# A change to a kernel

A Trainium2 kernel in Tile. Each change is traced through the code before it is run; then its result is given, and at the end why.

## The inputs

From the reference program:

~~~python
kernel_name = 'mk_adj_preln_d2_adj_512_dbc679'
def setup_inputs(seed: int = 0):
    np.random.seed(seed)
    _w = jnp.asarray
    def _rec_inputs():
        import jax
        import jax.numpy as jnp
        _gk = jax.random.key(seed)
        x = -0.0002928 + 1 * jax.random.normal(jax.random.fold_in(_gk, 1), (4096, 512), jnp.float32)
        _a = jax.random.bernoulli(jax.random.fold_in(_gk, 2), 0.0078125, (4096, 4096))
        _a = jnp.logical_or(_a, jnp.swapaxes(_a, -1, -2))
        _a = jnp.logical_or(_a, jnp.eye(4096, dtype=bool))
        _af = _a.astype(jnp.float32)
        _af = _af * jax.random.uniform(jax.random.fold_in(_gk, 3), (4096, 4096), jnp.float32, 0.05, 5.41998)
        adj = _af
        return x, adj
    x, adj = _rec_inputs()
    def _L0_gnn_setup():
        import jax, jax.numpy as jnp
        import numpy as np
        N = 8192
        D = 512
        key = jax.random.key(seed)
        ks = jax.random.split(key, 6)
        s = 1.0 / np.sqrt(D)
        return {'x': jax.random.normal(ks[0], (N, D), jnp.float32), 'spatial_encoding': jax.random.normal(ks[1], (N, N), jnp.float32), 'edge_encoding': jax.random.normal(ks[2], (N, N), jnp.float32), 'Wq': jax.random.normal(ks[3], (D, D), jnp.float32) * s, 'bq': jnp.zeros((D,), jnp.float32), 'Wk': jax.random.normal(ks[4], (D, D), jnp.float32) * s, 'bk': jnp.zeros((D,), jnp.float32), 'Wv': jax.random.normal(ks[5], (D, D), jnp.float32) * s, 'bv': jnp.zeros((D,), jnp.float32)}
    _L0_gnn_all = _L0_gnn_setup()
    _L0_gnn_in = {k: v for k, v in _L0_gnn_all.items() if k in ('Wq', 'bq', 'Wk', 'bk', 'Wv', 'bv', )}
    del _L0_gnn_all
    def _L1_gnn_setup():
        import jax, jax.numpy as jnp
        import numpy as np
        N, IN_DIM, OUT_DIM, NHEAD = (4096, 512, 64, 8)
        LK_ALPHA = 0.2
        EPS = 1e-06
        NEG_FILL = -32768.0
        key = jax.random.key(seed)
        kx, kw, ka1, ka2, kg = jax.random.split(key, 5)
        x = jax.random.normal(kx, (N, IN_DIM), dtype=jnp.float32)
        lim_w = 1.414 * np.sqrt(6.0 / (IN_DIM + OUT_DIM * NHEAD))
        W = jax.random.uniform(kw, (IN_DIM, OUT_DIM * NHEAD), minval=-lim_w, maxval=lim_w, dtype=jnp.float32)
        lim_a = 1.414 * np.sqrt(6.0 / (OUT_DIM + NHEAD))
        a1 = jax.random.uniform(ka1, (OUT_DIM, NHEAD), minval=-lim_a, maxval=lim_a, dtype=jnp.float32)
        a2 = jax.random.uniform(ka2, (OUT_DIM, NHEAD), minval=-lim_a, maxval=lim_a, dtype=jnp.float32)
        adj = (jax.random.uniform(kg, (N, N)) < 0.05).astype(jnp.float32)
        adj = jnp.maximum(adj, jnp.eye(N, dtype=jnp.float32))
        graph = adj
        mask = adj.astype(bool)
        a_ln = jnp.ones((OUT_DIM,), dtype=jnp.float32)
        b_ln = jnp.zeros((OUT_DIM,), dtype=jnp.float32)
        return {'x': x, 'graph': graph, 'mask': mask, 'W': W, 'a1': a1, 'a2': a2, 'a_ln': a_ln, 'b_ln': b_ln}
    _L1_gnn_all = _L1_gnn_setup()
    _L1_gnn_in = {k: v for k, v in _L1_gnn_all.items() if k in ('W', 'a1', 'a2', 'a_ln', 'b_ln', )}
    del _L1_gnn_all
    return {
        "x": x,
        "adj": adj,
        "L0_gnn_Wq": _L0_gnn_in["Wq"],
        "L0_gnn_bq": _L0_gnn_in["bq"],
        "L0_gnn_Wk": _L0_gnn_in["Wk"],
        "L0_gnn_bk": _L0_gnn_in["bk"],
        "L0_gnn_Wv": _L0_gnn_in["Wv"],
        "L0_gnn_bv": _L0_gnn_in["bv"],
        "L1_gnn_W": _L1_gnn_in["W"],
        "L1_gnn_a1": _L1_gnn_in["a1"],
        "L1_gnn_a2": _L1_gnn_in["a2"],
        "L1_gnn_a_ln": _L1_gnn_in["a_ln"],
        "L1_gnn_b_ln": _L1_gnn_in["b_ln"],
    }
~~~

## The kernel

This version passes the check below. Parts that the changes do not touch are left out, as marked.

~~~python
import math
from contextlib import ExitStack
import concourse.bass as bass
import concourse.tile as tile
from concourse import mybir
from concourse.bass import ts
from concourse.masks import make_identity
from concourse._compat import with_exitstack
F32 = mybir.dt.float32
BF16 = mybir.dt.bfloat16
AF = mybir.ActivationFunctionType
ALU = mybir.AluOpType
AX = mybir.AxisListType
PSUM = bass.MemoryType.PSUM
DRAM = bass.MemoryType.DRAM
P = 128
N = 4096
D = 512
NH = 8
HD = 64
NB = N // P
SB = 4
NS = NB // SB
KC = D // P
NC = N // 512
LN_EPS = 1e-5
STD_EPS = 1e-6
SLOPE = 0.2
NEG_FILL = -32768.0
LOWEST = -3.0e38
GC = 512
NI = N // GC
HG = 4
HF = HD - 1
# ... lines 35 to 68 left out
def fast_path(
# ... lines 70 to 80 left out
    w1: bass.AP,
    a1T: bass.AP,
    a2T: bass.AP,
    a_ln: bass.AP,
    b_ln: bass.AP,
    out: bass.AP,
):
    nc = tc.nc
    seq = tc.keep_in_program_order
    const = ctx.enter_context(tc.tile_pool(name="const", bufs=1))
    dram = ctx.enter_context(tc.tile_pool(name="dram", bufs=1, space=DRAM))
    ident = const.tile([P, P], F32, name="ident")
    make_identity(nc, ident)
    ident_b = const.tile([P, P], BF16, name="ident_b")
    nc.vector.tensor_copy(ident_b, ident)
    mhalf = const.tile([P, NH], F32, name="mhalf")
    nc.vector.memset(mhalf, -0.5)
    at2m = const.tile([P, NB, NH], F32, name="at2m")
    HB = HD + 1
    back = const.tile([P, 2, HB], F32, name="back")
# ... lines 101 to 106 left out
    q_d = dram.tile([NI, P, KC, GC], F32, name="q_d")
    x1_d = dram.tile([N, D], F32, name="x1_d")
    gT_d = dram.tile([NB, P, N], F32, name="gT_d")
    nT_d = dram.tile([NB, P, N], BF16, name="nT_d")
    z2_d = dram.tile([P, 2, N], BF16, name="z2_d")
    z1_d = dram.tile([P, 2, N], BF16, name="z1_d")
    nX_d = dram.tile([NB, P, D], F32, name="nX_d")
    own_d = dram.tile([N, D], F32, name="own_d")
    u4_d = dram.tile([NB, NH, P], F32, name="u4_d")
    def rsqrt(pool, v, shape, name):
        r = pool.tile(shape, F32, name=f"{name}r", tag=f"{name}r", bufs=2)
        w = pool.tile(shape, F32, name=f"{name}w", tag=f"{name}w", bufs=2)
        seq(nc.gpsimd.tensor_tensor(r, v, mhalf[:, 0 : shape[1]], ALU.pow))
        seq(nc.vector.tensor_mul(w, r, r))
        seq(nc.vector.tensor_mul(w, w, v))
        seq(nc.vector.tensor_scalar(w, w, -0.5, 1.5, ALU.mult, ALU.add))
        seq(nc.vector.tensor_mul(r, r, w))
        return r
    def layernorm_stats(pool, rows, name):
        st = pool.tile([P, SB, 6], F32, name=f"{name}st", tag=f"{name}st", bufs=2)
        mv = pool.tile([P, SB, 2], F32, name=f"{name}mv", tag=f"{name}mv", bufs=2)
        for b in range(SB):
            seq(nc.vector.bn_stats(st[:, b, :], rows[b]))
            seq(nc.vector.bn_aggr(mv[:, b, :], st[:, b, :]))
# ... lines 131 to 136 stand in the diff
        with tc.tile_pool(name="proj_c", bufs=1) as pc, tc.tile_pool(
            name="proj", bufs=2
        ) as work, tc.tile_pool(name="proj_ps", bufs=2, space=PSUM) as psum:
            wv_sb = pc.tile([P, KC, D], F32, name="wv_sb")
            a_sb = pc.tile([P, KC, D], F32, name="a_sb")
            c_sb = pc.tile([P, KC], F32, name="c_sb")
            bq_sb = pc.tile([P, KC], F32, name="bq_sb")
            bv_sb = pc.tile([P, D], F32, name="bv_sb")
            def load_x(sb):
                xt = work.tile([P, SB, D], F32, name="xt", tag="xt", bufs=2)
# ... lines 147 to 150 left out
            def hidden(sb, xt):
                mv, rstd = layernorm_stats(work, [xt[:, b, :] for b in range(SB)], "h")
                for b in range(SB):
                    seq(nc.vector.tensor_scalar(
                        xt[:, b, :], xt[:, b, :], mv[:, b, 0:1], rstd[:, b : b + 1],
                        ALU.subtract, ALU.mult,
                    ))
                for k in range(KC):
                    pt = psum.tile([P, 512], F32, name="pt", tag="pt", bufs=2)
                    for b in range(SB):
                        nc.tensor.transpose(pt[:, ts(b, P)], xt[:, b, ts(k, P)], ident)
                    nc.scalar.activation(hT[:, k, ts(sb, GC)], pt, AF.Relu)
            def values_of(sb):
                for b in range(SB):
                    pv = psum.tile([P, 512], F32, name="pv", tag="mm", bufs=4)
# ... lines 166 to 171 left out
            half_scale = 0.5 / math.sqrt(D)
            def queries(sb):
                qs = work.tile([P, KC, GC], F32, name="qs", tag="qs", bufs=2)
                for o in range(KC):
                    pq = psum.tile([P, 512], F32, name="pq", tag="mm", bufs=4)
                    for k in range(KC):
                        nc.tensor.matmul(
                            pq, a_sb[:, k, ts(o, P)], hT[:, k, ts(sb, GC)],
                            start=k == 0, stop=k == KC - 1,
                        )
                    nc.vector.tensor_scalar(
                        qs[:, o, :], pq, c_sb[:, o : o + 1], half_scale, ALU.add, ALU.mult
# ... lines 184 to 187 left out
            nc.scalar.dma_start(out=bv_sb, in_=bv[None, :].to_broadcast([P, D]))
            nc.scalar.dma_start(out=bq_sb, in_=bq.rearrange("(k p) -> p k", p=P))
            with tc.tile_pool(name="proj_a", bufs=1) as pa:
                turned = {}
                for name, w in (("q", wqT), ("k", wkT)):
                    raw = pa.tile([P, KC, D], F32, name="raw", tag="raw", bufs=1)
                    nc.scalar.dma_start(out=raw, in_=w.rearrange("(k p) o -> p k o", p=P))
                    turned[name] = pa.tile([P, KC, D], F32, name=f"w{name}_t")
                    for o in range(KC):
                        pt = psum.tile([P, 512], F32, name="pw", tag="pt", bufs=2)
                        for k in range(KC):
                            nc.tensor.transpose(pt[:, ts(k, P)], raw[:, k, ts(o, P)], ident)
                        nc.scalar.copy(turned[name][:, o, :], pt)
                for k in range(KC):
                    pa_ps = psum.tile([P, 512], F32, name="pa", tag="mm", bufs=4)
# ... lines 203 to 207 left out
                    nc.scalar.copy(a_sb[:, k, :], pa_ps)
                for e in range(KC):
                    pcb = psum.tile([P, 1], F32, name="pcb", tag="mm", bufs=4)
# ... lines 211 to 215 left out
                    nc.vector.tensor_copy(c_sb[:, e : e + 1], pcb)
            for sb in range(NS):
                if sb + 1 < NS:
                    xts[sb + 1] = load_x(sb + 1)
                hidden(sb, xts.pop(sb))
                values_of(sb)
                queries(sb)
# ... lines 223 to 280 stand in the diff
                nc.sync.dma_start(
                    out=ag, in_=adj[ts(ic, GC), ts(jt, P)].rearrange("(b p) c -> p b c", p=P)
                )
                raws[s] = ag
            def load_chunk(ic):
                queries_of[ic] = []
                for k in range(KC):
                    qt = work.tile([P, GC], F32, name="qt", tag="qt", bufs=5)
                    nc.sync.dma_start(out=qt, in_=q_d[ic, :, k, :])
                    queries_of[ic].append(qt)
            def load_residual(ic):
                rows_of[ic] = []
                for b in range(SB):
                    x1 = work.tile([P, D], F32, name="x1", tag="x1", bufs=4)
                    nc.sync.dma_start(out=x1, in_=x[ts(ic * SB + b, P), :])
                    rows_of[ic].append(x1)
            def swap(s):
                ic, jt = TILES[s]
                ag = raws.pop(s)
                pt = psum.tile([P, SB, P], F32, name="pt", tag="pt", bufs=1)
                for b in range(SB):
                    seq(nc.tensor.transpose(pt[:, b, :], ag[:, b, :], ident))
                aT = work.tile([P, GC], F32, name="aT", tag="aT", bufs=3)
                seq(nc.scalar.copy(aT, pt.rearrange("p b i -> p (b i)")))
                ng = work.tile([P, GC], BF16, name="ng", tag="ng", bufs=2)
                seq(nc.vector.tensor_scalar(ng, aT, 0.0, NEG_BIG, ALU.is_equal, ALU.mult))
                gs = work.tile([P, GC], F32, name="gs", tag="gs", bufs=2)
                seq(nc.vector.scalar_tensor_tensor(gs, ng, G_MASKED / NEG_BIG, aT, ALU.mult, ALU.add))
                nc.sync.dma_start(out=nT_d[jt, :, ts(ic, GC)], in_=ng)
                nc.sync.dma_start(out=gT_d[jt, :, ts(ic, GC)], in_=gs)
                turned[s] = aT
            def scores(s):
                ic, jt = TILES[s]
                ps = psum.tile([P, GC], F32, name="ps", tag="ps", bufs=2)
# ... lines 315 to 318 left out
                p = work.tile([P, GC], F32, name="p", tag="p", bufs=3)
                seq(nc.vector.tensor_add(p, turned.pop(s), ps))
                seq(nc.scalar.activation(p, p, AF.Exp, scale=2.0))
                if jt == 0:
                    totals[ic] = work.tile([P, GC], F32, name="total", tag="total", bufs=2)
# ... lines 324 to 327 left out
            def weighted(s):
                ic, jt = TILES[s]
                if jt == 0:
                    sums[ic] = [
                        psum.tile([P, D], F32, name=f"acc{b}", tag=f"acc{b}", bufs=1)
                        for b in range(SB)
                    ]
                p = probs.pop(s)
                for b in range(SB):
# ... lines 337 to 346 stand in the diff
                        pt4[:, b : b + 1], total[:, ts(b, P)], ones, start=True, stop=True
                    ))
                rinv = work.tile([P, SB], F32, name="rinv", tag="rinv", bufs=2)
                seq(nc.vector.reciprocal(rinv, pt4))
                seq(nc.vector.tensor_tensor(low0, low0, pt4, ALU.min))
                seq(nc.vector.tensor_tensor(high0, high0, pt4, ALU.max))
                x1s = rows_of.pop(ic)
                accs = sums.pop(ic)
                for b in range(SB):
                    seq(nc.vector.scalar_tensor_tensor(
# ... lines 357 to 484 stand in the diff
            load_residual(0)
# ... lines 486 to 492 stand in the diff
                    ic, jt = TILES[s]
                    if s + 2 < n_tiles:
                        swap(s + 2)
                    if s + 1 < n_tiles:
                        if TILES[s + 1][1] == 0:
                            load_chunk(TILES[s + 1][0])
                        scores(s + 1)
                    weighted(s)
                for f in later.pop(s, []):
                    f()
                if s < n_tiles and jt == NB - 1:
                    chunk_end(s, ic)
                if s + 1 < n_tiles and jt == 28 and ic + 1 < NI:
                    load_residual(ic + 1)
    gat = ctx.enter_context(tc.tile_pool(name="gat", bufs=1))
    nX = []
    gate = gat.tile([P, 1], F32, name="gate")
    with tc.tile_pool(name="ga", bufs=2) as work, tc.tile_pool(name="ga_ps", bufs=2, space=PSUM) as psum:
        JB = 4
        STEPS = [(ic, hg, jt) for ic in range(NI) for hg in range(NH // HG) for jt in range(NB)]
        n_steps = len(STEPS)
        loads, logits, zs, groups = {}, {}, {}, {}
# ... lines 515 to 529 stand in the diff
            rows = slice(ic * GC, (ic + 1) * GC)
            return rows, slice(hg * HG * HD, (hg + 1) * HG * HD)
        def open_group(n):
            ic, hg, _ = STEPS[n]
            z1 = work.tile([P, GC], BF16, name="z1", tag="z1", bufs=2)
            nc.sync.dma_start(out=z1, in_=z1_d[:, hg, ts(ic, GC)])
            u4 = work.tile([P, 2, GC], F32, name="u4", tag="u4", bufs=2)
            for e in range(2):
                nc.sync.dma_start(
                    out=u4[:, e, :].rearrange("p (b i) -> p b i", i=P),
                    in_=u4_d[ic * SB : (ic + 1) * SB, hg * HG + 2 + e, :]
                    .unsqueeze(0).to_broadcast([P, SB, P]),
# ... lines 542 to 549 left out
        def load_rows(n):
            ic, hg, _ = STEPS[n]
            for name, src in (("xi", x1_d), ("own", own_d)):
                t = work.tile([P, 2, SB, 2 * HD], F32, name=name, tag=name, bufs=1)
                for f, ap in enumerate(pair_rows(src, ic, hg)):
                    nc.sync.dma_start(out=t[:, f], in_=ap)
                groups[ic, hg][name] = t
        def z_sums(n):
            ic, hg, jt = STEPS[n]
            _, ng, z2 = loads[n // JB]
            pair = [None, None]
            for hf in (1, 0):
                pair[hf] = psum.tile([P, 2, GC], F32, name="d", tag="d", bufs=3)
            for hh in (2, 3, 0, 1):
                rows = slice(32 * hh, 32 * hh + 6)
                seq(nc.tensor.matmul(
                    pair[hh // 2][:, hh % 2, :], z2[rows, ts(jt % JB, P)],
                    groups[ic, hg]["z1"][rows, :], start=True, stop=False,
                ))
            for hh in (2, 3, 0, 1):
                seq(nc.tensor.matmul(
                    pair[hh // 2][:, hh % 2, :], ident_b, ng[:, jt % JB, :], start=False, stop=True
                ))
            zs[n] = pair
        def relu(n):
            t = work.tile([P, HG, GC], F32, name="t", tag="t", bufs=5)
            seq(nc.scalar.activation(t[:, 0:2, :], zs[n][0], AF.Relu, scale=4.0))
            logits[n] = t
        def leaky(n):
            ic, hg, jt = STEPS[n]
            t, pair, u4 = logits[n], zs.pop(n), groups[ic, hg]["u4"]
# ... lines 581 to 595 left out
        def values(n):
            ic, hg, jt = STEPS[n]
            grp = groups[ic, hg]
            if jt == 0:
                grp["acc"] = [
                    psum.tile([P, GC], F32, name=f"acc{hf}", tag=f"acc{hf}", bufs=1) for hf in range(2)
# ... lines 602 to 609 left out
        def finish(n, ic, hg):
# ... lines 611 to 614 left out
            def copies():
                for hf in range(2):
                    seq(nc.scalar.copy(ob[:, hf, :], grp["acc"][hf]))
            def to_rows(hf):
                pt = psum.tile([P, 2, GC], F32, name="pt1", tag="d", bufs=3)
                for b in range(SB):
                    col = (b % 2) * 2 * HB
                    seq(nc.tensor.matmul(
                        pt[:, b // 2, col : col + 2 * HB], ob[:, hf, ts(b, P)],
                        back.rearrange("p e c -> p (e c)"), start=True, stop=True,
                    ))
                grp["pt"] = pt[:, :, 0 : 4 * HB].rearrange("p k (q c) -> p k q c", c=HB)
            def divide(hf):
                v = grp.pop("pt")
                rinv = work.tile([P, 2, 4], F32, name="rinv1", tag="rinv1", bufs=2)
                seq(nc.vector.reciprocal(rinv, v[:, :, :, HD]))
                seq(nc.vector.tensor_tensor(low, low, v[:, :, :, HD], ALU.min))
                seq(nc.vector.tensor_tensor(high, high, v[:, :, :, HD], ALU.max))
                seq(nc.vector.tensor_mul(
                    y[:, hf].rearrange("p (k q) e -> p k q e", k=2), v[:, :, :, 0:HD],
                    rinv.unsqueeze(3).to_broadcast([P, 2, 4, HD]),
# ... lines 636 to 638 left out
            def add_own():
                seq(nc.vector.tensor_add(
                    flat(y), flat(y), grp["own"].rearrange("p f b d -> p (f b d)")
                ))
            def minus(hf):
                seq(nc.scalar.activation(e[:, hf], y[:, hf], AF.Relu, scale=-1.0))
            def exps(hf):
                seq(nc.scalar.activation(e[:, hf], e[:, hf], AF.Exp, scale=-1.0))
            def elu():
                seq(nc.vector.scalar_tensor_tensor(flat(e), flat(e), -1.0, flat(y), ALU.add, ALU.max))
            def close():
# ... lines 650 to 652 left out
                for f, ap in enumerate(pair_rows(out, ic, hg)):
# ... lines 654 to 658 left out
                (1, "mid", lambda: to_rows(0)), (1, "end", lambda: divide(0)),
                (2, "mid", lambda: to_rows(1)), (2, "end", lambda: divide(1)),
                (4, "top", add_own),
                (4, "end", lambda: minus(0)), (5, "end", lambda: minus(1)),
                (6, "end", lambda: exps(0)), (7, "end", lambda: exps(1)),
                (9, "top", elu), (10, "top", close),
            ):
# ... lines 666 to 686 stand in the diff
                open_group(n + 4)
            extra(n, "top")
            if 0 <= n - 3 < n_steps:
                values(n - 3)
                if n % JB == 2:
                    loads.pop((n - 3) // JB)
                if STEPS[n - 3][2] == NB - 1:
                    finish(n, *STEPS[n - 3][:2])
# ... lines 695 to 700 stand in the diff
                leaky(n)
            if n + 1 < n_steps:
                z_sums(n + 1)
                relu(n + 1)
            extra(n, "end")
        ends = work.tile([P, 4], F32, name="ends", tag="ends", bufs=1)
        nc.vector.tensor_reduce(ends[:, 0:1], low0, AX.X, ALU.min)
        nc.vector.tensor_reduce(ends[:, 1:2], low, AX.XY, ALU.min)
        nc.vector.tensor_reduce(ends[:, 2:3], high0, AX.X, ALU.max)
        nc.vector.tensor_reduce(ends[:, 3:4], high, AX.XY, ALU.max)
# ... lines 711 to 714 left out
        pl = psum.tile([4, P], F32, name="pl", tag="d", bufs=3)
        nc.tensor.transpose(pl, good, ident)
        worst = work.tile([4, 1], F32, name="worst", tag="worst", bufs=1)
        nc.vector.tensor_reduce(worst, pl, AX.X, ALU.min)
        pf = psum.tile([1, 4], F32, name="pf", tag="d", bufs=3)
        nc.tensor.transpose(pf, worst, ident[:4, :4])
        every = work.tile([1, 1], F32, name="every", tag="every", bufs=1)
        nc.vector.tensor_reduce(every, pf, AX.X, ALU.min)
        nc.vector.tensor_scalar(flag, every, 0.5, None, ALU.is_lt)
@with_exitstack
def general_path(
# ... lines 726 to 735 left out
    w1: bass.AP,
    a1T: bass.AP,
    a2T: bass.AP,
    a_ln: bass.AP,
    b_ln: bass.AP,
    out: bass.AP,
):
    nc = tc.nc
    const = ctx.enter_context(tc.tile_pool(name="const", bufs=1))
    dram = ctx.enter_context(tc.tile_pool(name="dram", bufs=1, space=DRAM))
    ident = const.tile([P, P], F32, name="ident")
    make_identity(nc, ident)
    q_d = dram.tile([NB, P, KC, P], F32, name="q_d")
    x1_d = dram.tile([N, D], F32, name="x1_d")
    def relu_layernorm_T(src, sb, work, psum):
        xt = work.tile([P, SB, D], F32, name="xt", tag="xt", bufs=2)
        nc.sync.dma_start(out=xt, in_=src[ts(sb, SB * P), :].rearrange("(c p) d -> p c d", p=P))
        st = work.tile([P, SB, 6], F32, name="st", tag="st", bufs=2)
        mv = work.tile([P, SB, 2], F32, name="mv", tag="mv", bufs=2)
# ... lines 755 to 758 left out
        rstd = work.tile([P, SB], F32, name="rstd", tag="rstd", bufs=2)
# ... lines 760 to 773 left out
    with tc.tile_pool(name="kv", bufs=1) as kv:
        kT = kv.tile([P, KC, N], F32, name="kT")
        v = kv.tile([P, NB, D], F32, name="v")
        with tc.tile_pool(name="proj_c", bufs=1) as pc, tc.tile_pool(
            name="proj", bufs=2
        ) as work, tc.tile_pool(name="proj_ps", bufs=2, space=PSUM) as psum:
# ... lines 780 to 820 left out
        with tc.tile_pool(name="attn", bufs=2) as work, tc.tile_pool(
            name="attn_ps", bufs=2, space=PSUM
        ) as psum:
# ... lines 824 to 828 left out
                xi = work.tile([P, D], F32, name="xi", tag="xi", bufs=3)
# ... lines 830 to 846 left out
            def weighted_values(i, s, xi, total):
# ... lines 848 to 856 left out
                last = None
                for g in range(NC):
# ... lines 859 to 868 left out
                    last = pT
# ... lines 870 to 884 left out
    gat = ctx.enter_context(tc.tile_pool(name="gat", bufs=1))
    nX = gat.tile([P, NB, D], F32, name="nX")
    at1 = gat.tile([P, NB, NH], F32, name="at1")
    at1s = gat.tile([P, NB, NH], F32, name="at1s")
    rows = gat.tile([3 * NH, N], BF16, name="rows")
    sel = gat.tile([3 * NH, NH, P], BF16, name="sel")
    with tc.tile_pool(name="gat_c", bufs=1) as pc, tc.tile_pool(name="gat_w", bufs=2) as work, tc.tile_pool(
        name="gat_ps", bufs=2, space=PSUM
    ) as psum:
        w1_sb = pc.tile([P, KC, D], F32, name="w1_sb")
# ... lines 895 to 897 left out
        aln_sb = pc.tile([P, HD], F32, name="aln_sb")
        bln_sb = pc.tile([P, HD], F32, name="bln_sb")
        for t, a in ((a1_sb, a1T), (a2_sb, a2T), (aln_sb, a_ln), (bln_sb, b_ln)):
            nc.scalar.dma_start(out=t, in_=a[None, :].to_broadcast(list(t.shape)))
        ident_b = pc.tile([P, P], BF16, name="ident_b")
# ... lines 903 to 909 left out
        def over_heads(t):
            return t.unsqueeze(1).to_broadcast([P, NH, HD])
        def over_dims(t):
            return t.unsqueeze(2).to_broadcast([P, NH, HD])
        for sb in range(NS):
            hT = relu_layernorm_T(x1_d, sb, work, psum)
            pr = psum.tile([3 * NH, SB * P], F32, name="pr", tag="pr", bufs=2)
            for c in range(SB):
# ... lines 918 to 924 left out
                mv = work.tile([P, NH, 2], F32, name="mv1", tag="mv1", bufs=2)
# ... lines 926 to 929 left out
                rstd = work.tile([P, NH], F32, name="rstd1", tag="rstd1", bufs=2)
# ... lines 931 to 939 left out
                for a, to in ((a1_sb, at1[:, b, :]), (a2_sb, at2)):
                    prod = work.tile([P, D], F32, name="prod", tag="prod", bufs=3)
                    nc.gpsimd.tensor_mul(prod, y, a)
                    nc.vector.tensor_reduce(to, heads(prod), AX.X, ALU.add)
                parts = work.tile([P, 3, NH], BF16, name="parts", tag="parts", bufs=2)
# ... lines 945 to 953 left out
    with tc.tile_pool(name="ga", bufs=2) as work, tc.tile_pool(name="ga_ps", bufs=2, space=PSUM) as psum:
# ... lines 955 to 1006 left out
        for n, (i, h) in enumerate(ITEMS):
# ... lines 1008 to 1026 left out
            last = None
            for g in range(NC):
# ... lines 1029 to 1037 left out
                last = pT
# ... lines 1039 to 1046 left out
_SHAPE = (N, D)
def kernel(**inputs):
# ... lines 1049 to 1069 left out
    for name, v in laid.items():
        v = np.ascontiguousarray(v)
        arrays[f"in_{name}_dram"] = v
        args.append(
            nc.dram_tensor(f"in_{name}_dram", v.shape, mybir.dt.from_np(v.dtype), kind="ExternalInput").ap()
        )
    args.append(nc.dram_tensor("out_dram", _SHAPE, F32, kind="ExternalOutput").ap())
# ... lines 1077 to 1080 left out
~~~

## The check

Each version is built for the chip and then run in the instruction-level simulator with its race detector on. The run must end, and the outputs must be finite and agree with the reference within bounds. A version can fail by a data race, a semaphore race, a deadlock, NaN or inf, wrong values, a read of memory that it has not written, or a refusal by the build. The simulator fills memory that was never written with NaN and refuses most reads of bytes that still belong to an earlier tile. Tile gives a tile its slot at its first write; tiles of one tag take their slots in the order in which the code first writes them, while other ready work may be reordered; a deadlock over slots is found when the kernel is built.

## Change 1, to the kernel above

~~~diff
--- before.py
+++ after.py
@@ -131,6 +131,165 @@
         v = pool.tile([P, SB], F32, name=f"{name}v", tag=f"{name}v", bufs=2)
         seq(nc.vector.tensor_scalar_add(v, mv[:, :, 1], LN_EPS))
         return mv, rsqrt(pool, v, [P, SB], name)
+    def row_maker(pool, small, later):
+        w1_sb = pool.tile([P, KC, D], F32, name="w1_sb", tag="w1", bufs=1)
+        nc.scalar.dma_start(out=w1_sb, in_=w1.rearrange("(k p) o -> p k o", p=P))
+        aa = [pool.tile([P, NH, HD], F32, name=f"a{e}_sb", tag=f"a{e}", bufs=1) for e in (1, 2)]
+        aln_sb = pool.tile([P, HD], F32, name="aln_sb", tag="aln", bufs=1)
+        bln_sb = pool.tile([P, HD], F32, name="bln_sb", tag="bln", bufs=1)
+        for t, a in ((aa[0], a1T), (aa[1], a2T)):
+            nc.scalar.dma_start(
+                out=t.rearrange("p h e -> p (h e)"), in_=a[None, :].to_broadcast([P, D])
+            )
+        for t, a in ((aln_sb, a_ln), (bln_sb, b_ln)):
+            nc.scalar.dma_start(out=t, in_=a[None, :].to_broadcast([P, HD]))
+        def over_heads(t):
+            return t.unsqueeze(1).to_broadcast([P, NH, HD])
+        def over_dims(t):
+            return t.unsqueeze(2).to_broadcast([P, NH, HD])
+        at_b = pool.tile([P, 2, NH], F32, name="at_b", tag="at_b", bufs=1)
+        sq0 = pool.tile([P, NH, HD], F32, name="sq0", tag="prod", bufs=1)
+        for e in range(2):
+            nc.vector.tensor_scalar_mul(aa[e], aa[e], SLOPE)
+            nc.vector.tensor_mul(sq0, aa[e], over_heads(bln_sb))
+            nc.vector.tensor_reduce(at_b[:, e, :], sq0, AX.X, ALU.add)
+            nc.vector.tensor_mul(aa[e], aa[e], over_heads(aln_sb))
+        bln2_sb = pool.tile([P, HD], F32, name="bln2_sb", tag="bln2", bufs=1)
+        nc.vector.tensor_scalar_mul(bln2_sb, bln_sb, 2.0)
+        coef = pool.tile([P, 2, 2, 2], F32, name="coef", tag="coef", bufs=1)
+        nc.vector.memset(coef[:, :, 0, :], 1.0)
+        nc.vector.memset(coef[:, :, 1, :], 5.0)
+        parts2 = []
+        for e in range(2):
+            pp = pool.tile([P, 4, HG, 32], BF16, name=f"parts{e}", tag=f"parts{e}", bufs=1)
+            nc.vector.memset(pp, 0.0)
+            nc.vector.memset(pp[:, 0:2, :, 3:6], 1.0)
+            nc.vector.memset(pp[:, 2:4, :, 0:3], 1.0)
+            parts2.append(pp)
+        def make_ready(ic, x1s, first, gap):
+            at = pool.tile([P, SB, 2, NH], F32, name="at", tag="at", bufs=2)
+            state = {}
+            def stats():
+                state["ln"] = layernorm_stats(pool, x1s, "l")
+            def norm(b):
+                mv, rstd = state["ln"]
+                xn = pool.tile([P, D], F32, name="xn", tag="xn", bufs=1)
+                seq(nc.vector.tensor_scalar(
+                    xn, x1s[b], mv[:, b, 0:1], rstd[:, b : b + 1], ALU.subtract, ALU.mult
+                ))
+                state["xn"] = xn
+            def turn():
+                xn = state.pop("xn")
+                m = small([P, KC, P])
+                for k in range(KC):
+                    seq(nc.tensor.transpose(m[:, k, :], xn[:, ts(k, P)], ident))
+                h1 = pool.tile([P, KC, P], F32, name="h1", tag="h1", bufs=1)
+                seq(nc.scalar.activation(h1, m, AF.Relu))
+                state["h1"] = h1
+            def project(b):
+                h1 = state.pop("h1")
+                m = small([P, NH, HD])
+                for k in range(KC):
+                    seq(nc.tensor.matmul(
+                        m.rearrange("p h e -> p (h e)"), h1[:, k, :], w1_sb[:, k, :],
+                        start=k == 0, stop=k == KC - 1,
+                    ))
+                y = pool.tile([P, NH, HD], F32, name="y", tag="y", bufs=1)
+                seq(nc.scalar.copy(y, m))
+                state["y", b] = y
+            def center(b):
+                y = state["y", b]
+                mean = pool.tile([P, NH], F32, name="mean", tag="mean", bufs=2)
+                seq(nc.vector.tensor_reduce(mean, y, AX.X, ALU.add))
+                seq(nc.vector.tensor_scalar_mul(mean, mean, 1.0 / HD))
+                seq(nc.vector.tensor_sub(y, y, over_dims(mean)))
+                sq = pool.tile([P, NH, HD], F32, name="sq", tag="prod", bufs=1)
+                seq(nc.scalar.activation(sq, y, AF.Square))
+                state["sq"] = sq
+            def scale(b):
+                y, sq = state["y", b], state.pop("sq")
+                var = pool.tile([P, NH], F32, name="var", tag="var", bufs=2)
+                seq(nc.vector.tensor_reduce(var, sq, AX.X, ALU.add))
+                seq(nc.vector.tensor_scalar(var, var, 1.0 / (HD - 1.0), 1e-30, ALU.mult, ALU.max))
+                r = rsqrt(pool, var, [P, NH], "s")
+                seq(nc.vector.tensor_mul(r, r, var))
+                seq(nc.vector.tensor_scalar_add(r, r, STD_EPS))
+                seq(nc.vector.reciprocal(r, r))
+                seq(nc.vector.tensor_mul(y, y, over_dims(r)))
+            def heads_at(b, e):
+                prod = pool.tile([P, NH, HD], F32, name="prod", tag="prod", bufs=1)
+                seq(nc.gpsimd.tensor_mul(prod, state["y", b], aa[e]))
+                state["prod"] = prod
+            def reduce_at(b, e):
+                seq(nc.vector.tensor_reduce(at[:, b, e, :], state.pop("prod"), AX.X, ALU.add))
+                seq(nc.vector.tensor_add(at[:, b, e, :], at[:, b, e, :], at_b[:, e, :]))
+            def own(b):
+                y = state.pop(("y", b))
+                o = pool.tile([P, NH, HD], F32, name="own", tag="own", bufs=1)
+                seq(nc.gpsimd.tensor_mul(o, y, over_heads(aln_sb)))
+                seq(nc.gpsimd.tensor_add(o, o, over_heads(bln2_sb)))
+                seq(nc.gpsimd.memset(y[:, :, HF : HF + 1], 1.0))
+                r = ic * SB + b
+                nc.sync.dma_start(out=own_d[ts(r, P), :], in_=o.rearrange("p h e -> p (h e)"))
+                nc.sync.dma_start(out=nX_d[r], in_=y.rearrange("p h e -> p (h e)"))
+            def split(b):
+                r = ic * SB + b
+                seq(nc.vector.tensor_scalar_mul(at2m[:, r, :], at[:, b, 1, :], -4.0))
+                at2c = pool.tile([P, NH], F32, name="at2c", tag="at2c", bufs=2)
+                seq(nc.vector.tensor_mul(
+                    at2c, at[:, b, 1, :], coef.rearrange("p g f e -> p (g f e)")
+                ))
+                pp = parts2[b % 2]
+                for e, (kind, first) in enumerate(((2, 3), (0, 0))):
+                    rest = pool.tile([P, 2, HG], F32, name="rest", tag="rest", bufs=2)
+                    left = (at2c if e else at[:, b, 0, :]).rearrange("p (g h) -> p g h", g=2)
+                    for n in range(3):
+                        piece = pp[:, kind : kind + 2, :, first + n]
+                        seq(nc.vector.tensor_copy(piece, left))
+                        if n < 2:
+                            seq(nc.vector.tensor_sub(rest, left, piece))
+                            left = rest
+            def sides(b):
+                r = ic * SB + b
+                m = small([P, 4, P])
+                for kind in range(4):
+                    seq(nc.tensor.matmul(
+                        m[:, kind, :], parts2[b % 2][:, kind].rearrange("p h r -> p (h r)"),
+                        ident_b, start=True, stop=True,
+                    ))
+                zc = pool.tile([P, 4, P], BF16, name="zc", tag="zc", bufs=2)
+                seq(nc.scalar.copy(zc, m))
+                nc.sync.dma_start(out=z2_d[:, :, ts(r, P)], in_=zc[:, 0:2, :])
+                nc.sync.dma_start(out=z1_d[:, :, ts(r, P)], in_=zc[:, 2:4, :])
+            def fours():
+                at1s = pool.tile([P, SB, NH], F32, name="at1s", tag="at1s", bufs=1)
+                seq(nc.vector.tensor_scalar_mul(at1s, at[:, :, 0, :], 4.0))
+                m = small([SB * NH, P])
+                seq(nc.tensor.transpose(m, at1s.rearrange("p b h -> p (b h)"), ident))
+                u4c = pool.tile([SB * NH, P], F32, name="u4c", tag="u4c", bufs=1)
+                seq(nc.scalar.copy(u4c, m))
+                nc.sync.dma_start(
+                    out=u4_d[ic * SB : (ic + 1) * SB].rearrange("b h p -> (b h) p"), in_=u4c
+                )
+            def at_step(d, f, *a):
+                later.setdefault(first + d, []).append(lambda: f(*a))
+            at_step(0, stats)
+            for b in range(SB):
+                d = 1 + gap * b
+                at_step(d, norm, b)
+                at_step(d, turn)
+                at_step(d + 1, project, b)
+                at_step(d + 2, center, b)
+                at_step(d + 3, scale, b)
+                at_step(d + 3, heads_at, b, 0)
+                at_step(d + 4, reduce_at, b, 0)
+                at_step(d + 4, heads_at, b, 1)
+                at_step(d + 5, reduce_at, b, 1)
+                at_step(d + 5, own, b)
+                at_step(d + 5, split, b)
+                at_step(d + 6, sides, b)
+            at_step(8 + gap * (SB - 1), fours)
+        return make_ready
     with tc.tile_pool(name="kv", bufs=1) as kv:
         hT = kv.tile([P, KC, N], F32, name="hT")
         v = kv.tile([P, NB, D], F32, name="v")
@@ -223,58 +382,15 @@
         with tc.tile_pool(name="attn", bufs=2) as work, tc.tile_pool(
             name="attn_ps", bufs=2, space=PSUM
         ) as psum:
-            w1_sb = work.tile([P, KC, D], F32, name="w1_sb", tag="w1", bufs=1)
-            nc.scalar.dma_start(out=w1_sb, in_=w1.rearrange("(k p) o -> p k o", p=P))
-            aa = [work.tile([P, NH, HD], F32, name=f"a{e}_sb", tag=f"a{e}", bufs=1) for e in (1, 2)]
-            aln_sb = work.tile([P, HD], F32, name="aln_sb", tag="aln", bufs=1)
-            bln_sb = work.tile([P, HD], F32, name="bln_sb", tag="bln", bufs=1)
-            for t, a in ((aa[0], a1T), (aa[1], a2T)):
-                nc.scalar.dma_start(
-                    out=t.rearrange("p h e -> p (h e)"), in_=a[None, :].to_broadcast([P, D])
-                )
-            for t, a in ((aln_sb, a_ln), (bln_sb, b_ln)):
-                nc.scalar.dma_start(out=t, in_=a[None, :].to_broadcast([P, HD]))
-            zero = work.tile([P, 1], F32, name="zero", tag="zero", bufs=1)
             ones = work.tile([P, 1], F32, name="ones", tag="ones", bufs=1)
-            nc.vector.memset(zero, 0.0)
             nc.vector.memset(ones, 1.0)
-            def over_heads(t):
-                return t.unsqueeze(1).to_broadcast([P, NH, HD])
-            def over_dims(t):
-                return t.unsqueeze(2).to_broadcast([P, NH, HD])
-            at_b = work.tile([P, 2, NH], F32, name="at_b", tag="at_b", bufs=1)
-            sq0 = work.tile([P, NH, HD], F32, name="sq0", tag="prod", bufs=1)
-            for e in range(2):
-                nc.vector.tensor_scalar_mul(aa[e], aa[e], SLOPE)
-                nc.vector.tensor_mul(sq0, aa[e], over_heads(bln_sb))
-                nc.vector.tensor_reduce(at_b[:, e, :], sq0, AX.X, ALU.add)
-                nc.vector.tensor_mul(aa[e], aa[e], over_heads(aln_sb))
-            bln2_sb = work.tile([P, HD], F32, name="bln2_sb", tag="bln2", bufs=1)
-            nc.vector.tensor_scalar_mul(bln2_sb, bln_sb, 2.0)
-            nc.vector.memset(back, 0.0)
-            mine = work.tile([P, 2], F32, name="mine", tag="mine", bufs=1)
-            lastm = work.tile([P, 1], F32, name="lastm", tag="lastm", bufs=1)
-            nc.vector.tensor_scalar_mul(lastm, aln_sb[:, HF : HF + 1], -1.0)
-            for e in range(2):
-                block = ident[:, e * HD : e * HD + HF]
-                nc.vector.tensor_mul(back[:, e, 0:HF], block, aln_sb[:, 0:HF])
-                nc.vector.tensor_reduce(mine[:, e : e + 1], block, AX.X, ALU.add)
-                nc.vector.tensor_mul(back[:, e, HF : HF + 1], mine[:, e : e + 1], lastm)
-                nc.vector.tensor_copy(back[:, e, HD:HB], ident[:, e * HD + HF : (e + 1) * HD])
-            coef = work.tile([P, 2, 2, 2], F32, name="coef", tag="coef", bufs=1)
-            nc.vector.memset(coef[:, :, 0, :], 1.0)
-            nc.vector.memset(coef[:, :, 1, :], 5.0)
-            parts2 = []
-            for e in range(2):
-                pp = work.tile([P, 4, HG, 32], BF16, name=f"parts{e}", tag=f"parts{e}", bufs=1)
-                nc.vector.memset(pp, 0.0)
-                nc.vector.memset(pp[:, 0:2, :, 3:6], 1.0)
-                nc.vector.memset(pp[:, 2:4, :, 0:3], 1.0)
-                parts2.append(pp)
+            later = {}
+            make_ready = row_maker(
+                work, lambda shape: psum.tile(shape, F32, name="m", tag="m", bufs=1), later
+            )
             TILES = [(ic, jt) for ic in range(NI) for jt in range(NB)]
             n_tiles = len(TILES)
             raws, turned, probs, queries_of, sums, rows_of, totals = {}, {}, {}, {}, {}, {}, {}
-            later = {}
             def load_adj0(s):
                 ic, jt = TILES[s]
                 ag = work.tile([P, SB, P], F32, name="ag", tag="ag", bufs=4)
@@ -337,10 +453,8 @@
                     seq(nc.tensor.matmul(
                         sums[ic][b], p[:, ts(b, P)], v[:, jt, :], start=jt == 0, stop=jt == NB - 1
                     ))
-            def small(shape):
-                return psum.tile(shape, F32, name="m", tag="m", bufs=1)
             def chunk_end(s, ic):
-                pt4 = small([P, SB])
+                pt4 = psum.tile([P, SB], F32, name="m", tag="m", bufs=1)
                 total = totals.pop(ic)
                 for b in range(SB):
                     seq(nc.tensor.matmul(
@@ -357,128 +471,20 @@
                         x1s[b], accs[b], rinv[:, b : b + 1], x1s[b], ALU.mult, ALU.add
                     ))
                     nc.sync.dma_start(out=x1_d[ts(ic * SB + b, P), :], in_=x1s[b])
-                at = work.tile([P, SB, 2, NH], F32, name="at", tag="at", bufs=2)
-                state = {}
-                def stats():
-                    state["ln"] = layernorm_stats(work, x1s, "l")
-                def norm(b):
-                    mv, rstd = state["ln"]
-                    xn = work.tile([P, D], F32, name="xn", tag="xn", bufs=1)
-                    seq(nc.vector.tensor_scalar(
-                        xn, x1s[b], mv[:, b, 0:1], rstd[:, b : b + 1], ALU.subtract, ALU.mult
-                    ))
-                    state["xn"] = xn
-                def turn():
-                    xn = state.pop("xn")
-                    m = small([P, KC, P])
-                    for k in range(KC):
-                        seq(nc.tensor.transpose(m[:, k, :], xn[:, ts(k, P)], ident))
-                    h1 = work.tile([P, KC, P], F32, name="h1", tag="h1", bufs=1)
-                    seq(nc.scalar.activation(h1, m, AF.Relu))
-                    state["h1"] = h1
-                def project(b):
-                    h1 = state.pop("h1")
-                    m = small([P, NH, HD])
-                    for k in range(KC):
-                        seq(nc.tensor.matmul(
-                            m.rearrange("p h e -> p (h e)"), h1[:, k, :], w1_sb[:, k, :],
-                            start=k == 0, stop=k == KC - 1,
-                        ))
-                    y = work.tile([P, NH, HD], F32, name="y", tag="y", bufs=1)
-                    seq(nc.scalar.copy(y, m))
-                    state["y", b] = y
-                def center(b):
-                    y = state["y", b]
-                    mean = work.tile([P, NH], F32, name="mean", tag="mean", bufs=2)
-                    seq(nc.vector.tensor_reduce(mean, y, AX.X, ALU.add))
-                    seq(nc.vector.tensor_scalar_mul(mean, mean, 1.0 / HD))
-                    seq(nc.vector.tensor_sub(y, y, over_dims(mean)))
-                    sq = work.tile([P, NH, HD], F32, name="sq", tag="prod", bufs=1)
-                    seq(nc.scalar.activation(sq, y, AF.Square))
-                    state["sq"] = sq
-                def scale(b):
-                    y, sq = state["y", b], state.pop("sq")
-                    var = work.tile([P, NH], F32, name="var", tag="var", bufs=2)
-                    seq(nc.vector.tensor_reduce(var, sq, AX.X, ALU.add))
-                    seq(nc.vector.tensor_scalar(var, var, 1.0 / (HD - 1.0), 1e-30, ALU.mult, ALU.max))
-                    r = rsqrt(work, var, [P, NH], "s")
-                    seq(nc.vector.tensor_mul(r, r, var))
-                    seq(nc.vector.tensor_scalar_add(r, r, STD_EPS))
-                    seq(nc.vector.reciprocal(r, r))
-                    seq(nc.vector.tensor_mul(y, y, over_dims(r)))
-                def heads_at(b, e):
-                    prod = work.tile([P, NH, HD], F32, name="prod", tag="prod", bufs=1)
-                    seq(nc.gpsimd.tensor_mul(prod, state["y", b], aa[e]))
-                    state["prod"] = prod
-                def reduce_at(b, e):
-                    seq(nc.vector.tensor_reduce(at[:, b, e, :], state.pop("prod"), AX.X, ALU.add))
-                    seq(nc.vector.tensor_add(at[:, b, e, :], at[:, b, e, :], at_b[:, e, :]))
-                def own(b):
-                    y = state.pop(("y", b))
-                    o = work.tile([P, NH, HD], F32, name="own", tag="own", bufs=1)
-                    seq(nc.gpsimd.tensor_mul(o, y, over_heads(aln_sb)))
-                    seq(nc.gpsimd.tensor_add(o, o, over_heads(bln2_sb)))
-                    seq(nc.gpsimd.memset(y[:, :, HF : HF + 1], 1.0))
-                    r = ic * SB + b
-                    nc.sync.dma_start(out=own_d[ts(r, P), :], in_=o.rearrange("p h e -> p (h e)"))
-                    nc.sync.dma_start(out=nX_d[r], in_=y.rearrange("p h e -> p (h e)"))
-                def split(b):
-                    r = ic * SB + b
-                    seq(nc.vector.tensor_scalar_mul(at2m[:, r, :], at[:, b, 1, :], -4.0))
-                    at2c = work.tile([P, NH], F32, name="at2c", tag="at2c", bufs=2)
-                    seq(nc.vector.tensor_mul(
-                        at2c, at[:, b, 1, :], coef.rearrange("p g f e -> p (g f e)")
-                    ))
-                    pp = parts2[b % 2]
-                    for e, (kind, first) in enumerate(((2, 3), (0, 0))):
-                        rest = work.tile([P, 2, HG], F32, name="rest", tag="rest", bufs=2)
-                        left = (at2c if e else at[:, b, 0, :]).rearrange("p (g h) -> p g h", g=2)
-                        for n in range(3):
-                            piece = pp[:, kind : kind + 2, :, first + n]
-                            seq(nc.vector.tensor_copy(piece, left))
-                            if n < 2:
-                                seq(nc.vector.tensor_sub(rest, left, piece))
-                                left = rest
-                def sides(b):
-                    r = ic * SB + b
-                    m = small([P, 4, P])
-                    for kind in range(4):
-                        seq(nc.tensor.matmul(
-                            m[:, kind, :], parts2[b % 2][:, kind].rearrange("p h r -> p (h r)"),
-                            ident_b, start=True, stop=True,
-                        ))
-                    zc = work.tile([P, 4, P], BF16, name="zc", tag="zc", bufs=2)
-                    seq(nc.scalar.copy(zc, m))
-                    nc.sync.dma_start(out=z2_d[:, :, ts(r, P)], in_=zc[:, 0:2, :])
-                    nc.sync.dma_start(out=z1_d[:, :, ts(r, P)], in_=zc[:, 2:4, :])
-                def fours():
-                    at1s = work.tile([P, SB, NH], F32, name="at1s", tag="at1s", bufs=1)
-                    seq(nc.vector.tensor_scalar_mul(at1s, at[:, :, 0, :], 4.0))
-                    m = small([SB * NH, P])
-                    seq(nc.tensor.transpose(m, at1s.rearrange("p b h -> p (b h)"), ident))
-                    u4c = work.tile([SB * NH, P], F32, name="u4c", tag="u4c", bufs=1)
-                    seq(nc.scalar.copy(u4c, m))
-                    nc.sync.dma_start(
-                        out=u4_d[ic * SB : (ic + 1) * SB].rearrange("b h p -> (b h) p"), in_=u4c
-                    )
-                def at_step(d, f, *a):
-                    later.setdefault(s + d, []).append(lambda: f(*a))
-                at_step(1, stats)
-                for b in range(SB):
-                    d = 2 + 7 * b
-                    at_step(d, norm, b)
-                    at_step(d, turn)
-                    at_step(d + 1, project, b)
-                    at_step(d + 2, center, b)
-                    at_step(d + 3, scale, b)
-                    at_step(d + 3, heads_at, b, 0)
-                    at_step(d + 4, reduce_at, b, 0)
-                    at_step(d + 4, heads_at, b, 1)
-                    at_step(d + 5, reduce_at, b, 1)
-                    at_step(d + 5, own, b)
-                    at_step(d + 5, split, b)
-                    at_step(d + 6, sides, b)
-                at_step(2 + 7 * SB, fours)
+                if ic + 1 < NI:
+                    make_ready(ic, x1s, s + 1, 7)
+            aln1 = work.tile([P, HD], F32, name="aln1", tag="aln1", bufs=1)
+            nc.scalar.dma_start(out=aln1, in_=a_ln[None, :].to_broadcast([P, HD]))
+            nc.vector.memset(back, 0.0)
+            mine = work.tile([P, 2], F32, name="mine", tag="mine", bufs=1)
+            lastm = work.tile([P, 1], F32, name="lastm", tag="lastm", bufs=1)
+            nc.vector.tensor_scalar_mul(lastm, aln1[:, HF : HF + 1], -1.0)
+            for e in range(2):
+                block = ident[:, e * HD : e * HD + HF]
+                nc.vector.tensor_mul(back[:, e, 0:HF], block, aln1[:, 0:HF])
+                nc.vector.tensor_reduce(mine[:, e : e + 1], block, AX.X, ALU.add)
+                nc.vector.tensor_mul(back[:, e, HF : HF + 1], mine[:, e : e + 1], lastm)
+                nc.vector.tensor_copy(back[:, e, HD:HB], ident[:, e * HD + HF : (e + 1) * HD])
             for s in range(4):
                 load_adj0(s)
             load_chunk(0)
@@ -486,7 +492,7 @@
             swap(0)
             swap(1)
             scores(0)
-            for s in range(n_tiles + 31):
+            for s in range(n_tiles):
                 if s + 4 < n_tiles:
                     load_adj0(s + 4)
                 if s < n_tiles:
@@ -515,15 +521,15 @@
         later = {}
         def load_adj(q):
             ic, _, jt = STEPS[q * JB]
-            g = work.tile([P, JB, GC], F32, name="g", tag="g", bufs=3)
+            g = work.tile([P, JB, GC], F32, name="g", tag="g", bufs=2)
             nc.sync.dma_start(
                 out=g, in_=gT_d[jt : jt + JB, :, ts(ic, GC)].rearrange("t p i -> p t i")
             )
-            ng = work.tile([P, JB, GC], BF16, name="nb", tag="nb", bufs=3)
+            ng = work.tile([P, JB, GC], BF16, name="nb", tag="nb", bufs=2)
             nc.sync.dma_start(
                 out=ng, in_=nT_d[jt : jt + JB, :, ts(ic, GC)].rearrange("t p i -> p t i")
             )
-            z2 = work.tile([P, JB * P], BF16, name="z2", tag="z2", bufs=3)
+            z2 = work.tile([P, JB * P], BF16, name="z2", tag="z2", bufs=2)
             nc.sync.dma_start(out=z2, in_=z2_d[:, STEPS[q * JB][1], jt * P : (jt + JB) * P])
             loads[q] = (g, ng, z2)
         def cols(ic, hg):
@@ -666,21 +672,33 @@
                 later.setdefault((n + d, place), []).append(f)
         open_group(0)
         load_adj(0)
-        for k in range(NS):
+        def load_features(k):
             nX.append(gat.tile([P, SB, NH, HD], F32, name=f"nX{k}"))
-            nc.scalar.dma_start(
+            nc.sync.dma_start(
                 out=nX[k].rearrange("p b h e -> p b (h e)"),
                 in_=nX_d[k * SB : (k + 1) * SB].rearrange("b p d -> p b d"),
             )
-        load_adj(1)
+        load_features(0)
+        left = {}
+        make_ready = row_maker(
+            work, lambda shape: psum.tile(shape, F32, name="m", tag="d", bufs=3), left
+        )
+        last = []
+        for b in range(SB):
+            t = work.tile([P, D], F32, name="x1", tag="x1", bufs=4)
+            nc.sync.dma_start(out=t, in_=x1_d[ts((NI - 1) * SB + b, P), :])
+            last.append(t)
+        make_ready(NI - 1, last, 0, 5)
         z_sums(0)
         relu(0)
         def extra(n, place):
             for f in later.pop((n, place), []):
                 f()
         for n in range(n_steps + 14):
-            if n % JB == 0 and n // JB + 2 < n_steps // JB:
-                load_adj(n // JB + 2)
+            if n % JB == 0 and n // JB + 1 < n_steps // JB:
+                load_adj(n // JB + 1)
+                if n // JB + 1 < NS:
+                    load_features(n // JB + 1)
             if n < n_steps and STEPS[n][2] == 12:
                 load_rows(n)
             if n + 4 < n_steps and STEPS[n + 4][2] == 0:
@@ -695,6 +713,8 @@
             if 0 <= n - 2 < n_steps:
                 exponent(n - 2)
             extra(n, "mid")
+            for f in left.pop(n, []):
+                f()
             if 0 <= n - 1 < n_steps:
                 weigh(n - 1)
             if n < n_steps:
~~~

### Trace

1. Hunks, in diff order.
 - Row work moves into `row_maker(pool, small, later)`. Its tags are w1, a1, a2, aln, bln, at_b, prod, bln2, coef, parts0/1, at, xn, h1, y, own, zc, at1s and others. `make_ready(ic, x1s, first, gap)` schedules the closures.
 - The attn pool drops its inline copy and `zero`, and calls `row_maker` with PSUM tag "m".
 - `small` goes; `pt4` takes tag "m" directly.
 - `chunk_end` calls `make_ready` only if `ic + 1 < NI`. `back` is now built from a new tile `aln1`.
 - The attn loop shrinks from `n_tiles + 31` to `n_tiles` trips.
 - The ga pool: g, nb and z2 go from 3 buffers to 2.
 - The ga pool: `load_features(k)` replaces the upfront nX loads. A second `row_maker(work, ...)` uses PSUM tag "d" and dictionary `left`. Four x1 tiles are reloaded, then `make_ready(NI - 1, last, 0, 5)`.
 - The ga loop: `load_adj` runs one group ahead instead of two, and `left.pop(n, [])` runs after "mid".

2. Does the shortened attn loop drop any work? The last deferred chunk is ic=6, with `chunk_end` at s=6*32+31=223, so first=224. The last item is `fours` at 224+8+7*3=253. The loop ends at s=255, so everything is popped. Chunk 7 schedules nothing there. Closed by `range(n_tiles)` with n_tiles=256.

3. Who writes `back` and `aln1`? `aln1` is filled by `nc.scalar.dma_start(out=aln1, ...)` before `lastm` and the products read it. `back` gets a memset, then columns 0..62, 63 and 64 for each e. Its readers in `to_rows` come later. Whether a left-out line names the deleted `zero` is not visible; the printed lines never use it.

4. Chunk 7 in the ga phase: times with first=0, gap=5. `stats` runs at n=0. For b=0,1,2,3, d is 1, 6, 11, 16. `project` runs at 2, 7, 12, 17; `own` and `split` at 6, 11, 16, 21; `sides` at 7, 12, 17, 22; `fours` at 23.

5. Are DRAM rows 28 to 31 written before they are read, in code order? `load_adj(7)` and `load_features(7)` run at n=24, from `n // JB + 1` = 7. `nX_d[31]` is written at n=21 and the `z2_d` columns at n=22. `u4_d` and `z1_d` of chunk 7 are needed only for ic=7. `at2m` row 31 is written at n=21 and serves jt=31. The code order is right.

6. Does halving the load buffers run short? `load_adj(1)` at n=0 takes the second slot, and `load_adj(2)` at n=4 wants the slot of q=0. That group is read through weigh(3), which runs at n=4, after the load in code order. The DMA simply waits for that release, and no reader of q=0 depends on q=2. The `z_sums` that first needs q=2 is z_sums(8), at n=7. No cycle there.

7. PSUM tag "d", 3 slots. One slot is [P,2,GC] F32 = 4 KiB = 2 banks; three make 6 banks, and acc0 and acc1 make 8. At the point of `left`, `zs[n]` holds up to two slots and the third serves `m`. At n=7 `sides(0)` and then `project(1)` each take an `m`, and each is emptied by a scalar copy written just after its matmuls. `pt1` first appears after `finish` at n=34, while `left` ends at n=23. Its matmul outputs stay within one bank of 2 KiB. Closed.

8. Per-row tags inside `row_maker`. "prod" has one slot: sq (center, d+2) is reduced in `scale` at d+3, before `heads_at` writes it; prod e=0 is reduced at d+4 before e=1. "y" has one slot: y(b) is last read in `own(b)` at d+5, and y(b+1) is written at d+6. The transitions run forward.

9. Do the new tags collide with tags the ga pool already had? The pool is the same object `work`. `load_rows` loops over `("xi", x1_d), ("own", own_d)` and makes `work.tile([P, 2, SB, 2 * HD], F32, name=name, tag=name, bufs=1)`. So tag "own" exists with one slot. The new `own(b)` makes `pool.tile([P, NH, HD], F32, name="own", tag="own", bufs=1)` in the same pool. Differing shapes are sized to the larger, 4 KiB, so both kinds of tile share one slot. In the attn pool only `own(b)` used that tag.

10. First writes of tag "own" by hand, in code order:
 - n=6: `own(0)`, `nc.gpsimd.tensor_mul(o, ...)`, released after its DMA to `own_d`.
 - n=11: `own(1)`, likewise.
 - n=12: `STEPS[12][2] == 12` calls `load_rows(12)`, whose DMA fills `groups[0, 0]["own"]`. This call stands near the loop top.
 - n=16: `own(2)` needs the slot.
 - n=21: `own(3)`.
 The tile of n=12 is read by `add_own`, `grp["own"].rearrange(...)`. `finish` is called when `STEPS[n - 3][2] == NB - 1`, at n=34, and `add_own` is listed `(4, "top", add_own)`, so at n=38.

11. Can `add_own` of group (0,0) run without `own(2)`? It adds into `flat(y)`, which `divide` writes from `pt1`, which comes from `ob`, copied from `grp["acc"]`. That accumulator is complete only after values for jt=0..31. For jt=28..31 those need the features of chunk 7, `nX[7]`, loaded from `nX_d[28:32]`.
 `nX_d[30]` is stored in `own(2)` itself, after `nc.gpsimd.memset(y[:, :, HF : HF + 1], 1.0)`, which `seq` keeps behind the two multiplies and adds into `o`. The first of those waits for the "own" slot.

12. Might looser ordering break that circle? Without `seq`, the memset of y must still follow `tensor_mul(o, y, ...)`, since it overwrites bytes of y that this instruction reads. The tag y has one slot besides, so y(3) and `nX_d[31]` also need y(2) released. The circle is therefore one of data and slots: own(2) waits for `add_own`; `add_own` waits for jt=30; jt=30 waits for nX[7]; nX[7] waits for own(2). Could `own(2)` be placed before `load_rows(12)`? Tiles of one tag are first written in code order, n=12 before n=16, so no.

13. Remaining places. `add_own` runs on VectorE and `own` on GpSimd, both with SBUF operands; no GpSimd instruction reads PSUM. New SBUF is roughly 33 KiB for the row work against 13 KiB freed by g, nb and z2. The full total cannot be formed, because several ga tiles are left out. The `bufs` cut suggests room was sought, but that does not settle it.

14. Weighing. DRAM order, PSUM slots and the shortened loop close. The one-slot tag "own", shared by `load_rows` and `own(b)`, gives a cycle on every schedule: `load_rows(12)` holds the slot until n=38, and work needed to reach n=38 waits for that slot at n=16. Slot cycles are found at build time, so this is expected as a deadlock. A space refusal is the only rival that could be met earlier, and its total is not visible.

Verdict before the run: it deadlocks (chance of passing: 4 in 100).

### Result

The version deadlocked.

~~~text
DeadlockException: Deadlock detected!
Tile xi_12332 (needed by I-12333, InstDMACopy from kernel.py::561) is waiting for a slot of tag 'xi' (without tag= or offset=, a tile's tag is its name) of pool 'ga' (bufs=1); all of that tag's slots are held by xi_11343.
Tile z1_12733 (needed by I-12734, InstDMACopy from kernel.py::541) is waiting for a slot of tag 'z1' (without tag= or offset=, a tile's tag is its name) of pool 'ga' (bufs=2); all of that tag's slots are held by z1_10816, z1_11902.
Tile u4_12735 (needed by I-12736, InstDMACopy from kernel.py::544) is waiting for a slot of tag 'u4' (without tag= or offset=, a tile's tag is its name) of pool 'ga' (bufs=2); all of that tag's slots are held by u4_10818, u4_11904.
Tile g_11483 (needed by I-11484, InstDMACopy from kernel.py::525) is waiting for a slot of tag 'g' (without tag= or offset=, a tile's tag is its name) of pool 'ga' (bufs=2); all of that tag's slots are held by g_11177, g_11335.
Tile z2_11657 (needed by I-11658, InstDMACopy from kernel.py::533) is waiting for a slot of tag 'z2' (without tag= or offset=, a tile's tag is its name) of pool 'ga' (bufs=2); all of that tag's slots are held by z2_11339, z2_11487.
Tile nb_11655 (needed by I-11656, InstDMACopy from kernel.py::529) is waiting for a slot of tag 'nb' (without tag= or offset=, a tile's tag is its name) of pool 'ga' (bufs=2); all of that tag's slots are held by nb_11337, nb_11485.
Tile own_11498 (needed by I-11499, InstTensorTensor from kernel.py::229) is waiting for a slot of tag 'own' (without tag= or offset=, a tile's tag is its name) of pool 'ga' (bufs=1); all of that tag's slots are held by own_11346.
Tile d_11574 (needed by I-11577, InstMatmult from kernel.py::571) is waiting for a slot of tag 'd' (without tag= or offset=, a tile's tag is its name) of pool 'ga_ps' (bufs=3); all of that tag's slots are held by d_11573, m_11551, m_11560.
[cut]
~~~

## Trying a fix

Steps 9 to 12 found this: `own_11498` is the `o` of `own(2)`, and its holder `own_11346` is the `load_rows(12)` tile. The repair tried here parts the two uses of tag "own"; `o` can share "prod", already drained by `reduce_at(b, 1)`, adding no slot.

~~~diff
--- before.py
+++ after.py
@@ -226,5 +226,5 @@
             def own(b):
                 y = state.pop(("y", b))
-                o = pool.tile([P, NH, HD], F32, name="own", tag="own", bufs=1)
+                o = pool.tile([P, NH, HD], F32, name="own", tag="prod", bufs=1)
                 seq(nc.gpsimd.tensor_mul(o, y, over_heads(aln_sb)))
                 seq(nc.gpsimd.tensor_add(o, o, over_heads(bln2_sb)))
~~~

`own(b)` writes `o` after `reduce_at(b, 1)` has read the last product, and the store to `own_d` frees the slot before the next `sq` in `center(b + 1)`, two steps later at gap 5. Nothing in that chain waits for `add_own`. The shape equals the other "prod" tiles, so space does not grow. The remaining risks are the ga total, tags on left-out lines such as those of `finish`, and the three "d" slots, which appear to drain in order. Chance of passing: 82 in 100.

The patched version passed the check.

The run confirms that the patched version builds, ends and agrees with the reference; it was not run on a chip. The patch cures the fault and keeps the whole change. It gives up an overlap in both pools: `center(b + 1)` may write `sq` only after the store of `o` to `own_d` has left the slot. A tag of its own for `o` at the same line would avoid that, at the cost of a slot.

## Why change 1 failed

The rule is Tile's, as printed in the check: tiles of one tag are first written in code order. With one slot, a later tile can start only when the earlier one is released, and here that release depends on work behind the later tile. Before the change, `own(b)` drew from the `attn` pool and `load_rows` from `ga`, so the equal tag names never met.

On a chip. The build stops while the instructions are being ordered, so no program exists and nothing reaches a chip.

The trace in hindsight. Step 9 decided it, by finding the same tag in one pool, and step 10 placed the holder at n=12 and the waiter at n=16. Step 11's "two multiplies and adds into `o`" miscounts if read as two of each, since `own` has one `tensor_mul` and one `tensor_add` there. Step 11 closes the circle through `nX[7]` at jt=28..31, which rests on the left-out body of `values`. The message shows the jam sooner: a `d` tile, likely of `z_sums(18)`, finds no slot, while two `m` tiles, likely of `sides(2)` and `project(3)`, hold two of the three. `project(3)` cannot copy into the one `y` slot until `own(2)` has read it. Step 6's "read through weigh(3)" also rests on left-out lines. The waits on `g`, `nb` and `z2` follow from the same stall, since the patched version keeps two buffers there and passes. The space doubt of step 13 is settled by that pass too: the patch leaves the slots of the `ga` pool as they were.

To carry over. When a helper that allocates tiles is called with another phase's pool, list the tags already used there. For each shared tag, whatever its number of slots, check whether freeing the slot that a later tile takes depends on work that needs that later tile.
